# A change to a kernel

A Trainium2 kernel in raw Bass. Each change is traced through the code before it is run; then its result is given, and at the end why.

## The inputs

From the reference program:

~~~python
kernel_name = 'mk_xattn_seq_d4_seqx_r8_da5dc4'
~~~

The reference program's inputs, by name, type and shape:

~~~text
x: float32 [4, 256, 256]
ctx_2048: float32 [4, 256, 256]
mask_Bx1xSxS2_ff0: float32 [4, 1, 256, 256]
mask_BxS2_ik0: int32 [4, 256]
L0_xattn_Wq: float32 [256, 256]
L0_xattn_bq: float32 [256]
L0_xattn_Wk: float32 [256, 64]
L0_xattn_bk: float32 [64]
L0_xattn_Wv: float32 [256, 64]
L0_xattn_bv: float32 [64]
L0_xattn_Wo: float32 [256, 256]
L0_xattn_bo: float32 [256]
L0_xattn_gamma: float32 [256]
L0_xattn_beta: float32 [256]
L1_xattn_ln1_scale: float32 [256]
L1_xattn_ln1_offset: float32 [256]
L1_xattn_wq1: float32 [256, 2048]
L1_xattn_bq1: float32 [2048]
L1_xattn_wk1: float32 [256, 2048]
L1_xattn_bk1: float32 [2048]
L1_xattn_wv1: float32 [256, 2048]
L1_xattn_bv1: float32 [2048]
L1_xattn_wo1: float32 [2048, 256]
L1_xattn_bo1: float32 [256]
L1_xattn_bias_k1: float32 [1, 1, 16, 128]
L1_xattn_bias_v1: float32 [1, 1, 16, 128]
L1_xattn_ln2_scale: float32 [256]
L1_xattn_ln2_offset: float32 [256]
L1_xattn_wq2: float32 [256, 2048]
L1_xattn_bq2: float32 [2048]
L1_xattn_wk2: float32 [256, 2048]
L1_xattn_bk2: float32 [2048]
L1_xattn_wv2: float32 [256, 2048]
L1_xattn_bv2: float32 [2048]
L1_xattn_wo2: float32 [2048, 256]
L1_xattn_bo2: float32 [256]
L1_xattn_bias_k2: float32 [1, 1, 16, 128]
L1_xattn_bias_v2: float32 [1, 1, 16, 128]
L1_xattn_ln_mlp_scale: float32 [256]
L1_xattn_ln_mlp_offset: float32 [256]
L1_xattn_w_fc1: float32 [256, 1024]
L1_xattn_b_fc1: float32 [1024]
L1_xattn_w_fc2: float32 [1024, 256]
L1_xattn_b_fc2: float32 [256]
L2_xattn_w_q: float32 [256, 256]
L2_xattn_w_k: float32 [256, 256]
L2_xattn_w_v: float32 [256, 256]
L2_xattn_w_o: float32 [256, 256]
L2_xattn_alpha: float32 []
L3_xattn_q_w: float32 [256, 256]
L3_xattn_q_b: float32 [256]
L3_xattn_kv_w: float32 [256, 512]
L3_xattn_kv_b: float32 [512]
L3_xattn_out_w: float32 [256, 256]
L3_xattn_out_b: float32 [256]
L3_xattn_postnorm_w: float32 [256]
L3_xattn_mlp_w1: float32 [256, 1024]
L3_xattn_mlp_b1: float32 [1024]
L3_xattn_mlp_w2: float32 [1024, 256]
L3_xattn_mlp_b2: float32 [256]
~~~

## The kernel

This version passes the check below. Parts that the changes do not touch are left out, as marked.

~~~python
from contextlib import ExitStack
import concourse.bass as bass
from concourse import mybir
F32 = mybir.dt.float32
F32R = mybir.dt.float32r
BF16 = mybir.dt.bfloat16
I32 = mybir.dt.int32
ACT = mybir.ActivationFunctionType
ALU = mybir.AluOpType
AXX = mybir.AxisListType.X
P = 128
B = 4
S = 256
TOK = B * S
NT = TOK // P
D = 256
KC = D // P
BANK = 512
FAR = -1e30
class Core:
# ... lines 21 to 29 left out
    def sb(self, name, shape, dt=F32):
        return self.stack[-1].enter_context(self.nc.sbuf_tensor(name, shape, dt))
    def ps(self, name, shape, dt=F32):
        return self.stack[-1].enter_context(self.nc.psum_tensor(name, shape, dt))
    def sem(self, name):
        return self.outer.enter_context(self.nc.semaphore(name))
    def push(self):
        self.stack.append(ExitStack())
    def pop(self):
        self.stack.pop().close()
def norm_transpose(k, name, X, hT, xn, ident, eps, scale=None, offset=None, rms=False):
    nc = k.nc
    k.push()
# ... lines 43 to 52 left out
    with nc.Block() as block:
        @block.vector
        def _(dve):
# ... lines 56 to 59 left out
            for t in range(NT):
                ins = nc.vector.bn_stats(stats[:, t, :], X[:, t, :])
# ... lines 62 to 65 left out
            if rms:
                link(nc.vector.tensor_tensor(ms[:, :], mv[:, :, 0], mv[:, :, 0], ALU.mult))
# ... lines 68 to 73 left out
            for t in range(NT):
                if rms:
                    ins = nc.vector.tensor_scalar(xn[:, t, :], X[:, t, :], rstd[:, t:t + 1], None, ALU.mult)
                else:
                    ins = nc.vector.tensor_scalar(xn[:, t, :], X[:, t, :], mv[:, t, 0:1], rstd[:, t:t + 1],
                                                  ALU.subtract, ALU.mult)
                ins.then_inc(tile_normed, 1)
        @block.tensor
        def _(pe):
            for half in range(2):
                for c in range(KC):
                    for t in range(4):
                        if c == 0:
                            pe.wait_ge(tile_normed, NT * use + 4 * half + t + 1)
                        ins = nc.tensor.transpose(ps[:, 2 * half + c, t * P:(t + 1) * P],
                                                  xn[:, 4 * half + t, c * P:(c + 1) * P], ident)
                    ins.then_inc(transposed, 1)
        @block.scalar
        def _(act):
            act.wait_ge(var_ready, use + 1)
            nc.scalar.activation(sd[:, :], ms[:, :], ACT.Sqrt).then_inc(sd_ready, 1)
            for half in range(2):
                for c in range(KC):
                    act.wait_ge(transposed, 4 * use + 2 * half + c + 1)
                    ins = nc.scalar.activation(hT[:, c, half * BANK:(half + 1) * BANK], ps[:, 2 * half + c, :],
                                               ACT.Identity, bias=offset[:, c:c + 1] if offset is not None else 0.0,
                                               scale=scale[:, c:c + 1])
            ins.then_inc(hT_act, 1)
            act.wait_ge(hT_act, use + 1)
    k.pop()
def transpose_tokens(k, name, X, xT, ident):
    nc = k.nc
    k.push()
    ps = k.ps(f"{name}_ps", [P, 4, BANK])
    transposed = k.sem(f"{name}_transposed")
    copied = k.sem(f"{name}_copied")
    with nc.Block() as block:
        @block.tensor
        def _(pe):
            for n in range(4):
                half, c = n // KC, n % KC
                for t in range(4):
                    ins = nc.tensor.transpose(ps[:, n, t * P:(t + 1) * P],
                                              X[:, 4 * half + t, c * P:(c + 1) * P], ident)
                ins.then_inc(transposed, 1)
        @block.scalar
        def _(act):
            for n in range(0, 4, 2):
                act.wait_ge(transposed, n + 1)
                nc.scalar.copy(xT[:, n % KC, (n // KC) * BANK:(n // KC + 1) * BANK], ps[:, n, :]).then_inc(copied, 1)
        @block.vector
        def _(dve):
            for n in range(1, 4, 2):
                dve.wait_ge(transposed, n + 1)
                nc.vector.tensor_copy(xT[:, n % KC, (n // KC) * BANK:(n // KC + 1) * BANK],
# ... lines 129 to 135 stand in the diff
    KEYS = W // J
    ST = KEYS // P
    RH = P // J
    FD = 32 // J
# ... lines 140 to 142 left out
    SHARED = J == 4
    NV = ST // 2
    STEPS = B * 16
    OCTETS = STEPS // 8
# ... lines 147 to 149 left out
    RAW = [("kq", 0)] if SHARED else [("k", 0), ("q", 0)]
# ... lines 151 to 155 left out
                2: ("qs", 0, 0), 3: ("k", 0, 1), 4: ("qs", 1, 0), 5: ("q", 0, 1)}
    def planned(n):
        v, at = (n // 8 + 2, n % 8 - 8) if n % 8 >= 6 else (n // 8 + 1, n % 8)
        if at not in PLAN or v + PLAN[at][2] >= OCTETS:
# ... lines 160 to 170 stand in the diff
    k.push()
    psS = k.ps(f"{name}_psS", [P, 2, W])
    psT = k.ps(f"{name}_psT", [P, W])
    psM = k.ps(f"{name}_psM", [P, BANK])
# ... lines 175 to 223 left out
    def bank_of(job):
        M = order[job]
        if job[0] == 0:
# ... lines 227 to 235 left out
    def place(eng, v, i, signal):
        for j in range(J):
            r = slice(j * RH, (j + 1) * RH)
            src = Kst[r, i % 2, :].bitcast(F32).rearrange("p (c s) -> p c s", c=KPJ)
            eng.tensor_copy(Kbd[r, v % 2, i * KPJ:(i + 1) * KPJ, j, :], src).then_inc(signal, 1)
    def steps():
        for n in range(STEPS + TAIL):
            u = n // 8 - 1
            yield n, u, n % 8, n < STEPS, u >= 0
    with nc.Block() as block:
        @block.sync
        def _(sp):
            sp.dma_start(Sm[:, 0:2].rearrange("p a w -> p (a w)"), sel_dram).then_inc(sel_in, 16)
            for b in range(B if mask_dram is not None else 0):
                if b >= 2:
# ... lines 251 to 256 stand in the diff
                bank, before = bank_of((v, kind, i))
                slot, b, c4 = v % 2, v // 2, v % 2
                if before > 0:
                    pe.wait_ge(m_free, before)
                if kind in ("ks", "qs"):
                    pe.wait_ge(parts_ready, raw_of(v, kind))
                if kind in ("k", "kq"):
                    which = 0 if SHARED else c4
                    for s, keyT in enumerate(keyTs):
# ... lines 266 to 287 left out
            def v_job(b, v, u):
                if u >= 0:
                    pe.wait_ge(out_ready, u + 1)
                if b * NV + v > 0:
                    pe.wait_ge(v_ready, b * NV + v)
                for i in range(2):
                    t = 2 * v + i
                    src, tt = keyTs[v], 2 * b + i
                    for c in range(KC):
                        ins = nc.tensor.matmul(psC[:, i * VN:(i + 1) * VN], src[:, c, tt * P:(tt + 1) * P],
                                               wv[:, c, :], start=(c == 0), stop=(c == KC - 1))
                ins.then_inc(v_done, 1)
            def score(n):
                b, c4, qt, gg = where(n)
                v = n // 8
                if n % 8 == 0:
                    pe.wait_ge(m_free, order[v, "qs", 1] + 1)
# ... lines 305 to 314 left out
            for load in loads:
                pe.wait_ge(*load)
            for j in first_jobs:
                if j[1:] == STACKS[0]:
                    pe.wait_ge(sel_ready, 1)
                job(*j)
# ... lines 321 to 330 stand in the diff
                for half in range(2):
                    if in_range:
                        if half == 0:
                            pe.wait_ge(exped, n + 1)
                        if n >= 1:
                            pe.wait_ge(pt_second if half else pt_first, n)
                        for t in range(4 * half, 4 * half + 4):
                            ins = nc.tensor.transpose(psT[:, t * P:(t + 1) * P], Sm[:, n % SM, t * P:(t + 1) * P],
                                                      ident)
                        ins.then_inc(turned, 1)
                    if lags and s < 3:
                        b, c4 = u // 2, u % 2
                        if s == 0 and half == 0:
                            pe.wait_ge(pt_first, 8 * u + 8)
                            pe.wait_ge(pt_second, 8 * u + 8)
                            pe.wait_ge(v_ready, (b + 1) * NV)
# ... lines 347 to 356 left out
                if lags and s == 2:
                    pe.wait_ge(rec_ready, u + 1)
                    for qt in range(2):
                        ins = nc.tensor.transpose(psC[0:4 * J, S + qt * P:S + (qt + 1) * P], rec[:, qt, :], ident)
                    ins.then_inc(rec_turned, 1)
# ... lines 362 to 367 stand in the diff
                    v_job(*v_job_at(n), u)
        @block.scalar
        def _(act):
            def evacuate(v, kind, i):
                M = order[v, kind, i]
# ... lines 373 to 395 left out
                    ins = nc.scalar.copy(Kst[:, i % 2, :], bank[:, :])
                if kind == "qs":
                    ins = nc.scalar.copy(Qst[:, v % 2, 2 * i:2 * i + 2, :].rearrange("p c s -> p (c s)"), bank[:, :])
                ins.then_inc(m_free, 1)
# ... lines 400 to 406 stand in the diff
                    b, c4, qt, gg = where(n)
                    act.wait_ge(maxed, n + 1)
                    if n >= 16 and s == 0:
# ... lines 410 to 422 left out
                if 1 <= n <= STEPS and act_copies(n - 1):
                    t = n - 1
                    slot, octets = pt_slot(t)
                    act.wait_ge(turned, 2 * t + 1)
                    if octets > 0:
                        act.wait_ge(pv_done, octets)
# ... lines 429 to 434 stand in the diff
        def _(dve):
            def parts(v, kind, i):
                a, z = {"k": (0, NK), "q": (NK, NK + S), "kq": (0, NK + S)}[kind]
                slot, raw = v % 2, raw_of(v, kind)
                dve.wait_ge(m_free, order[v, kind, i] + 1)
                if v >= 2:
                    dve.wait_ge(m_done, order[v - 2, "qs", 1] + 1)
                nc.vector.tensor_copy(hi[:, slot, a:z], full[:, a:z]).then_inc(hi_ready, 1)
                dve.wait_ge(hi_ready, raw)
                if SHARED:
                    nc.vector.tensor_tensor(hi[64:128, slot, 0:NK], full[64:128, 0:NK],
                                            hi[64:128, slot, 0:NK].bitcast(F32), ALU.subtract)
                    a = NK
                nc.vector.tensor_tensor(lo[:, slot, a:z], full[:, a:z], hi[:, slot, a:z].bitcast(F32),
                                        ALU.subtract).then_inc(parts_ready, 1)
            def v_out(b, v):
# ... lines 451 to 456 stand in the diff
                row = bv_row.rearrange("p (g d) -> p g d", d=FD)
                for j in range(J):
                    for t in range(2):
                        a, r = (src[:, t], row) if SHARED else (src[:, t, j::J], row[:, j::J])
                        ins = nc.vector.tensor_tensor(Vpad[:, b % 2, 2 * v + t, :, j, FD * j:FD * (j + 1)], a, r, ALU.add)
# ... lines 462 to 476 stand in the diff
                    b, c4, qt, gg = where(n)
                    if mask_dram is not None and n % 16 == 0:
                        dve.wait_ge(mask_in[b % 2], 16 * (b // 2 + 1))
# ... lines 480 to 482 left out
                    for j in range(J):
                        ins = nc.vector.tensor_tensor_reduce(Sm[:, n % SM, j * KEYS:(j + 1) * KEYS],
                                                             psS[:, n % 2, j * KEYS:(j + 1) * KEYS], mask_of(b, qt),
# ... lines 486 to 491 stand in the diff
                    if octets > 0:
                        dve.wait_ge(pv_done, octets)
                    qt = (t // 4) % 2
                    for half in range(act_copies(t), 2):
# ... lines 496 to 499 left out
                if n >= 3 and v_job_at(n - 3):
                    v_out(*v_job_at(n - 3))
                if n >= 3 and planned(n - 3) and planned(n - 3)[1:] in RAW:
                    parts(*planned(n - 3))
# ... lines 504 to 508 left out
                if lags and s == 5:
# ... lines 510 to 512 left out
                    nc.vector.tensor_tensor(attnT[:, c4, b * S:(b + 1) * S], psC[:, 0:S], R[:, :], ALU.mult
                                            ).then_inc(out_ready, 1)
        @block.gpsimd
        def _(pool):
            pool.wait_ge(zeroed, 1)
            nc.gpsimd.memset(Kbd[:, 1].rearrange("p c j s -> p (c j s)").bitcast(F32), 0.0
                             ).then_inc(zeroed, 1)
            nc.gpsimd.memset(Vpad[:, :].rearrange("p w a b c d -> p (w a b c d)"), 0.0).then_inc(v_zeroed, 1)
            for v in range(1, OCTETS if SHARED else 1):
                for i in range(NKS):
                    if v == 1 and i == 0:
                        pool.wait_ge(zeroed, 2)
                        pool.wait_ge(v_zeroed, 1)
                    pool.wait_ge(m_free, order[v, "ks", i] + 1)
                    if v >= 2 and i == 0:
                        pool.wait_ge(scored, 8 * (v - 1))
                    place(nc.gpsimd, v, i, placed)
    k.pop()
def out_projection(k, name, inT, nch, w, X, residual, row, load=None):
    nc = k.nc
    k.push()
    ps = k.ps(f"{name}_ps", [P, NT, BANK])
    addend = k.sb(f"{name}_addend", [P, NT, D])
    (done, added), use = k.out_sems, k.out_uses
    k.out_uses += 1
# ... lines 538 to 543 stand in the diff
                                           start=(c == 0), stop=(c == nch - 1))
                ins.then_inc(done, 1)
        @block.vector
        def _(dve):
            if load is not None:
                dve.wait_ge(*load)
            nc.vector.tensor_tensor(addend[:, :, :], residual[:, :, :], row.unsqueeze(1).broadcast_to([P, NT, D]),
                                    ALU.add).then_inc(added, 1)
            dve.wait_ge(added, 2 * use + 1)
            for t in range(NT):
                dve.wait_ge(done, NT * use + t + 1)
                ins = nc.vector.tensor_tensor(X[:, t, :], ps[:, t, 0:D], addend[:, t, :], ALU.add)
            ins.then_inc(added, 1)
    k.pop()
def hidden_layer(k, name, hT, w1, b1, gT, func, nf):
    nc = k.nc
    k.push()
    ps = k.ps(f"{name}_ps", [P, 8, BANK])
    (done, read), before = k.hidden_sems, k.hidden_uses * 2 * nf
    k.hidden_uses += 1
    with nc.Block() as block:
        @block.tensor
        def _(pe):
            for n in range(2 * nf):
                f, half = n // 2, n % 2
                if n >= 8:
                    pe.wait_ge(read, before + n - 7)
                for c in range(KC):
                    ins = nc.tensor.matmul(ps[:, n % 8, :], w1[:, c, f * P:(f + 1) * P],
                                           hT[:, c, half * BANK:(half + 1) * BANK],
                                           start=(c == 0), stop=(c == KC - 1))
                ins.then_inc(done, 1)
        @block.scalar
        def _(act):
            for n in range(2 * nf):
                f, half = n // 2, n % 2
                act.wait_ge(done, before + n + 1)
                nc.scalar.activation(gT[:, f, half * BANK:(half + 1) * BANK], ps[:, n % 8, :], func,
                                     bias=b1[:, f:f + 1]).then_inc(read, 1)
    k.pop()
def split_parts(k, name, tensors, more):
    nc = k.nc
    hi_ready = k.sem(f"{name}_hi_ready")
    with nc.Block() as block:
        more(block)
        @block.scalar
        def _(act):
            for full, hi, lo in tensors:
                for c in range(KC):
                    nc.scalar.copy(hi[:, c, :], full[:, c, :]).then_inc(hi_ready, 1)
        @block.vector
        def _(dve):
            for n, (full, hi, lo) in enumerate(tensors):
                for c in range(KC):
                    dve.wait_ge(hi_ready, KC * n + c + 1)
                    nc.vector.tensor_tensor(lo[:, c, :], full[:, c, :], hi[:, c, :].bitcast(F32), ALU.subtract)
def wide_head_attention(k, name, h_parts, c_parts, wqk_dram, wv_dram, wo_dram, X, ident, bq, bk, bias_k, bias_v,
# ... lines 601 to 610 left out
    k.push()
# ... lines 612 to 617 left out
    wo_full = k.sb(f"{name}_wo_full", [P, 2, D])
    wqk = k.sb(f"{name}_wqk", [P, 2, 2, KC, 2 * P], F32R)
    wv = k.sb(f"{name}_wv", [P, 2, KC, 2 * P], F32R)
    wo = k.sb(f"{name}_wo", [P, 2, 2, D], F32R)
    qT = k.sb(f"{name}_qT", [P, 2, 2, TOK], F32R)
    kT = k.sb(f"{name}_kT", [P, 2, 2, B, KW], F32R)
# ... lines 624 to 627 left out
    ctxT = k.sb(f"{name}_ctxT", [P, 2, CTX, TOK], F32R)
# ... lines 629 to 662 left out
    for u in range(NU + 5):
        p, r = divmod(u, 8)
        if r == 0 and p < PAIRS:
            job = ("v", p, 3)
        elif 1 <= r <= 4 and p >= 1:
            job = ("o", p - 1, r - 1)
        elif r >= 5 and p + 1 < PAIRS:
            job = ("v", p + 1, r - 5)
        else:
            continue
        vo_at[u] = job
        vo_jobs.append(job)
    vo_number = {job: i + 1 for i, job in enumerate(vo_jobs)}
    def v_jobs_to(p, i):
        return 4 * p + i + 1
    with nc.Block() as block:
        @block.sync
        def _(sp):
            def load_output_weights(p):
                if p >= 1:
                    sp.wait_ge(wo_split, p)
                sp.dma_start(wo_full[:, :].rearrange("p h n -> p (h n)"), wo_dram[p]).then_inc(wo_in, 16)
            for h in range(H):
                if h >= 2:
                    sp.wait_ge(wqk_split, h - 1)
                sp.dma_start(wqk_full[:, h % 2].rearrange("p c n -> p (c n)"), wqk_dram[h]
                             ).then_inc(wqk_in[h % 2], 16)
                if h % 2 == 0:
                    p = h // 2
                    if p >= 1:
                        sp.wait_ge(wv_split, p)
                    sp.dma_start(wv_full[:, :].rearrange("p c n -> p (c n)"), wv_dram[p]).then_inc(wv_in, 16)
                    if p >= 1:
                        load_output_weights(p - 1)
            load_output_weights(PAIRS - 1)
        @block.gpsimd
        def _(pool):
# ... lines 700 to 707 left out
            def split_qk(h):
# ... lines 709 to 713 left out
                link(nc.gpsimd.tensor_scalar(q, q, SCALE, None, ALU.mult))
# ... lines 715 to 728 left out
            def add_key(h):
                if h >= 2:
                    pool.wait_ge(scored, 4 * (h - 1))
                for part in range(2):
                    ins = nc.gpsimd.tensor_copy(kT[:, h % 2, part, :, S:KS],
                                                key[:, part, h:h + 1].bitcast(F32).unsqueeze(2).broadcast_to([P, B, 1]))
# ... lines 735 to 742 left out
            for slot in range(2):
                for part in range(2):
                    nc.gpsimd.memset(kT[:, slot, part, :, KS:KW].bitcast(F32), 0.0)
# ... lines 746 to 754 left out
            nc.gpsimd.tensor_tensor(X[:, :].rearrange("p t d -> p (t d)"), X[:, :].rearrange("p t d -> p (t d)"),
                                    bo_row.unsqueeze(1).broadcast_to([P, NT, D]), ALU.add).then_inc(x_ready, 1)
# ... lines 757 to 774 left out
        def _(pe):
# ... lines 776 to 790 left out
            def value_or_output(kind, p, i):
# ... lines 792 to 802 left out
                for j in range(2):
                    t = 2 * i + j
                    for x, y in TERMS:
                        for c in range(2):
# ... lines 807 to 810 left out
                            ins = nc.tensor.matmul(psP[:, 1, j * D:(j + 1) * D], first, second,
# ... lines 812 to 844 left out
            for u in range(NU + 5):
# ... lines 846 to 850 left out
                if u < NU:
# ... lines 852 to 854 left out
                    for qt in range(2):
                        for st in range(2):
                            ins = nc.tensor.transpose(psT[:, st * S + qt * P:st * S + (qt + 1) * P],
                                                      Pr[:, u % 2, qt, st * P:(st + 1) * P], ident)
# ... lines 859 to 919 left out
        def _(dve):
# ... lines 921 to 933 left out
            def take(kind, p, i):
                dve.wait_ge(vo_done, vo_number[kind, p, i])
                if kind == "v":
# ... lines 937 to 939 left out
                    row = vrow[:, 2 * p * P:2 * (p + 1) * P].unsqueeze(1).broadcast_to([P, 2, 2 * P])
                    ins = nc.vector.tensor_tensor(v_full[:, (n - 1) % 2, :].rearrange("p (t n) -> p t n", t=2),
                                                  psP[:, 1, :].rearrange("p (t n) -> p t n", t=2), row, ALU.add)
                else:
# ... lines 944 to 947 left out
                    x = X[:, 2 * i:2 * i + 2, :].rearrange("p t d -> p (t d)")
# ... lines 949 to 968 left out
            for u in range(NU + 6):
                h, b = divmod(u, 4)
                if u < NU:
# ... lines 972 to 976 left out
                    for qt in range(2):
                        ins = nc.vector.tensor_scalar(Pr[:, u % 2, qt, 0:S], Pr[:, u % 2, qt, 0:S],
                                                      rec[:, u % 2, qt:qt + 1], None, ALU.mult)
# ... lines 980 to 994 left out
    k.pop()
def norm_rows(k, name, X, eps, gamma, beta):
    nc = k.nc
    k.push()
# ... lines 999 to 1006 left out
    with nc.Block() as block:
        @block.vector
        def _(dve):
# ... lines 1010 to 1014 left out
            for t in range(NT):
                ins = nc.vector.bn_stats(stats[:, t, :], X[:, t, :])
# ... lines 1017 to 1023 left out
            for t in range(NT):
                ins = nc.vector.tensor_scalar(X[:, t, :], X[:, t, :], mv[:, t, 0:1], rstd[:, t:t + 1],
                                              ALU.subtract, ALU.mult)
            link(ins)
            link(nc.vector.tensor_tensor(X[:, :, :], X[:, :, :], gamma.unsqueeze(1).broadcast_to([P, NT, D]), ALU.mult))
            link(nc.vector.tensor_tensor(X[:, :, :], X[:, :, :], beta.unsqueeze(1).broadcast_to([P, NT, D]), ALU.add))
        @block.scalar
        def _(act):
            act.wait_ge(var_ready, 1)
            nc.scalar.activation(sd[:, :], ve[:, :], ACT.Sqrt).then_inc(sd_ready, 1)
    k.pop()
def single_head_attention(k, name, xT, cT, X, w, w_in, alpha, ident):
    nc = k.nc
    SCALE = D ** -0.5
    k.push()
    qT = k.sb(f"{name}_qT", [P, KC, TOK])
    kT = k.sb(f"{name}_kT", [P, KC, TOK])
    v = k.sb(f"{name}_v", [P, NT, D])
    k.push()
# ... lines 1043 to 1047 left out
    with nc.Block() as block:
        @block.tensor
        def _(pe):
            pe.wait_ge(w_in, 16)
            for n in range(NJ):
                if n >= 8:
                    pe.wait_ge(by_dve if n % 2 else by_act, (n - 8) // 2 + 1)
                if n < 8:
                    a, oc, half = n // 4, n // 2 % 2, n % 2
                    for c in range(KC):
                        ins = nc.tensor.matmul(ps[:, n % 8, :], w[:, c, a, oc * P:(oc + 1) * P],
                                               (xT, cT)[a][:, c, half * BANK:(half + 1) * BANK],
                                               start=(c == 0), stop=(c == KC - 1))
                else:
                    for i in range(2):
                        t = 2 * (n - 8) + i
                        for c in range(KC):
                            ins = nc.tensor.matmul(ps[:, n % 8, i * D:(i + 1) * D], cT[:, c, t * P:(t + 1) * P],
                                                   w[:, c, 2, :], start=(c == 0), stop=(c == KC - 1))
                ins.then_inc(proj_done, 1)
# ... lines 1068 to 1073 left out
        def _(act):
            for n in range(0, NJ, 2):
                act.wait_ge(proj_done, n + 1)
                nc.scalar.activation(target(n), ps[:, n % 8, :], ACT.Copy, scale=SCALE if n < 4 else 1.0
                                     ).then_inc(by_act, 1)
        @block.vector
        def _(dve):
            for n in range(1, NJ, 2):
                dve.wait_ge(proj_done, n + 1)
                nc.vector.tensor_scalar(target(n), ps[:, n % 8, :], SCALE if n < 4 else 1.0, None, ALU.mult
                                        ).then_inc(by_dve, 1)
    k.pop()
# ... lines 1086 to 1106 left out
    with nc.Block() as block:
        @block.tensor
        def _(pe):
# ... lines 1110 to 1118 left out
            for n in range(NT):
# ... lines 1120 to 1125 left out
                for st in range(2):
                    ins = nc.tensor.transpose(psT[:, st, qt * P:(qt + 1) * P], Pr[:, n % 2, st * P:(st + 1) * P],
                                              ident)
# ... lines 1129 to 1140 left out
                for i in range(2):
# ... lines 1142 to 1144 left out
                    for c in range(KC):
                        ins = nc.tensor.matmul(psD[:, t % 2, 0:D], cxT[:, c, i * P:(i + 1) * P], w[:, c, 3, :],
# ... lines 1147 to 1167 left out
        def add(dve, t):
            dve.wait_ge(d_done, t + 1)
            nc.vector.scalar_tensor_tensor(out=X[:, t, :], in0=psD[:, t % 2, 0:D], scalar=alpha, in1=X[:, t, :],
                                           op0=ALU.mult, op1=ALU.add).then_inc(added, 1)
        @block.vector
        def _(dve):
            for n in range(NT):
# ... lines 1175 to 1184 left out
                nc.vector.tensor_scalar(Pr[:, n % 2, :], Pr[:, n % 2, :], rec[:, n % 2:n % 2 + 1], None,
                                        ALU.mult).then_inc(normed, 1)
# ... lines 1187 to 1191 left out
    k.pop()
COLS = ["g_bq", "g_bk", "l_bq", "l_bk",
        "ln1_scale", "ln1_offset", "bq1", "bk1", "bias_k1", "bias_v1",
        "ln2_scale", "ln2_offset", "bq2", "bk2", "bias_k2", "bias_v2",
        "ln_mlp_scale", "ln_mlp_offset", "b_fc1", "alpha", "postnorm_w", "mlp_b1"]
ROWS = ["g_bv", "g_bo", "gamma", "beta", "bo1", "bo2", "b_fc2", "l_bv", "l_bo", "mlp_b2"]
def cross_attention_stack(nc, a, at_col, at_row, out):
    with ExitStack() as outer:
        k = Core(nc, outer)
        X = k.sb("X", [P, NT, D])
        cT = k.sb("cT", [P, KC, TOK])
        NCOL, NROW = a["cols"].shape[1], a["rows"].shape[1]
        cols = k.sb("cols", [P, NCOL])
        rows = k.sb("rows", [P, NROW])
        consts = k.sb("consts", [P, 3 * P])
        ident = consts[:, 0:P]
        expand_g = consts[0:16, P:2 * P]
        expand_l = consts[0:8, 2 * P:3 * P]
        def col(name, dt=None):
            o, w = at_col[name]
            return cols[:, o:o + w]
# ... lines 1213 to 1219 stand in the diff
        mask_in = [k.sem(f"mask_in{i}") for i in range(2)]
        prep = k.sem("vectors_prepared")
        k.push()
        xT = k.sb("xT", [P, KC, TOK])
        g_wo = k.sb("g_wo", [P, KC, D])
        k.push()
        g_w = k.sb("g_w", [P, KC, D + P + 64])
        mask = k.sb("mask", [P, 2, 2, S])
# ... lines 1228 to 1258 stand in the diff
        c_parts = [k.sb(f"cT_{part}", [P, KC, TOK], F32R) for part in ("high", "low")]
        for i in (1, 2):
            k.push()
            h_parts = [k.sb(f"hT{i}_{part}", [P, KC, TOK], F32R) for part in ("high", "low")]
            vrow = k.sb(f"vrow{i}", [P, 16 * P])
            k.push()
            hT = k.sb(f"hT{i}", [P, KC, TOK])
            k.push()
            xn = k.sb(f"ln{i}_xn", [P, NT, D])
            norm_transpose(k, f"ln{i}", X, hT, xn, ident, 1e-5, col(f"ln{i}_scale"), col(f"ln{i}_offset"))
            k.pop()
            bvr = k.sb(f"bias_v_row{i}", [P, 16 * P])
            rows_in = k.sem(f"v_rows_in{i}")
            def value_row(block):
                @block.sync
                def _(sp):
                    sp.dma_start(vrow[:, :], a[f"bv{i}"].broadcast_to([P, 16 * P])).then_inc(rows_in, 16)
                    sp.dma_start(bvr[:, :], a[f"bias_v{i}"].broadcast_to([P, 16 * P])).then_inc(rows_in, 16)
                @block.gpsimd
                def _(pool):
                    pool.wait_ge(rows_in, 32)
                    nc.gpsimd.tensor_tensor(vrow[:, :], vrow[:, :], bvr[:, :], ALU.subtract)
            split_parts(k, f"parts{i}", [(hT, *h_parts)] + ([(cT, *c_parts)] if i == 1 else []), value_row)
            k.pop()
            wide_head_attention(k, f"wide{i}", h_parts, c_parts, a[f"wqk{i}"], a[f"wv{i}"], a[f"wo{i}"],
                                X, ident, col(f"bq{i}"), col(f"bk{i}"), col(f"bias_k{i}"), col(f"bias_v{i}"), vrow,
                                row(f"bo{i}"))
            k.pop()
        k.pop()
        xT = hT = k.sb("xT_later", [P, KC, TOK])
        def mlp(name, w1_dram, w2_dram, b1, func, residual, b2, norm):
            k.push()
            w1 = k.sb(f"{name}_w1", [P, KC, 1024])
            w2 = k.sb(f"{name}_w2", [P, 8, D])
            gT = k.sb(f"{name}_gT", [P, 8, TOK])
            xn = k.sb(f"{name}_xn", [P, NT, D])
            w_in = k.sem(f"{name}_w_in")
            with nc.Block() as block:
                @block.sync
                def _(sp):
                    sp.dma_start(w1[:, :].rearrange("p c n -> p (c n)"), w1_dram).then_inc(w_in, 16)
                    sp.dma_start(w2[:, :].rearrange("p c n -> p (c n)"), w2_dram).then_inc(w_in, 16)
                    sp.wait_ge(w_in, 32)
            norm(xn)
            hidden_layer(k, f"{name}_1", hT, w1, b1, gT, func, 8)
            out_projection(k, f"{name}_2", gT, 8, w2, X, residual, b2)
            k.pop()
        mlp("mlp1", a["w_fc1"], a["w_fc2"], col("b_fc1"), ACT.Gelu, X, row("b_fc2"),
            lambda xn: norm_transpose(k, "ln_mlp", X, hT, xn, ident, 1e-5, col("ln_mlp_scale"), col("ln_mlp_offset")))
        k.push()
        s_w = k.sb("s_w", [P, KC, 4, D])
        s_in = k.sem("s_weights_in")
        with nc.Block() as block:
            @block.sync
            def _(sp):
                sp.dma_start(s_w[:, :].rearrange("p c a n -> p (c a n)"), a["s_w"]).then_inc(s_in, 16)
        transpose_tokens(k, "x2", X, xT, ident)
        single_head_attention(k, "one", xT, cT, X, s_w, s_in, col("alpha"), ident)
        k.pop()
        transpose_tokens(k, "x3", X, xT, ident)
        l_wo = k.sb("l_wo", [P, KC, D])
        k.push()
        l_w = k.sb("l_w", [P, KC, 3 * D])
        far = k.sb("far", [P, B, 2 * S], BF16)
        k.push()
        mask_int = k.sb("mask_int", [P, B * S], I32)
        l_in = k.sem("l_weights_in")
        lm_in = k.sem("l_mask_in")
        far_ready = k.sem("far_ready")
        with nc.Block() as block:
            @block.sync
            def _(sp):
                sp.dma_start(mask_int[:, :], a["key_mask"].broadcast_to([P, B * S])).then_inc(lm_in, 16)
                sp.dma_start(l_w[:, :].rearrange("p c n -> p (c n)"), a["l_w"]).then_inc(l_in, 16)
                sp.dma_start(l_wo[:, :].rearrange("p c n -> p (c n)"), a["l_wo"]).then_inc(l_in, 16)
            @block.vector
            def _(dve):
                nc.vector.memset(far[:, :, S:2 * S], 0.0)
                dve.wait_ge(lm_in, 16)
                nc.vector.tensor_scalar(far[:, :, 0:S], mask_int[:, :].rearrange("p (b s) -> p b s", b=B), 0.0, FAR,
                                        ALU.is_equal, ALU.mult).then_inc(far_ready, 1)
                dve.wait_ge(far_ready, 1)
        k.pop()
# ... lines 1342 to 1348 stand in the diff
        saved = X
        X = LX
        mlp("mlp3", a["mlp_w1"], a["mlp_w2"], col("mlp_b1"), ACT.Gelu_apprx_tanh, saved, row("mlp_b2"),
            lambda xn: norm_transpose(k, "rms", X, hT, xn, ident, 1e-6, col("postnorm_w"), None, rms=True))
        stored = k.sem("stored")
        with nc.Block() as block:
            @block.sync
            def _(sp):
                sp.dma_start(out.rearrange("(n p) d -> p n d", p=P), X[:, :]).then_inc(stored, 16)
                sp.wait_ge(stored, 16)
def kernel(**inputs):
# ... lines 1360 to 1372 left out
    col = {
        "g_bq": by_feature(v[L0 + "bq"]), "g_bk": by_feature(np.tile(v[L0 + "bk"], 2)),
        "l_bq": by_feature(v[L3 + "q_b"]), "l_bk": by_feature(kv_b[:, 0]),
        "alpha": np.broadcast_to(v[L2 + "alpha"].reshape(1, 1), (128, 1)),
        "postnorm_w": by_feature(v[L3 + "postnorm_w"]), "mlp_b1": by_feature(v[L3 + "mlp_b1"]),
    }
    for n in COLS:
        if n not in col:
            col[n] = by_feature(v[L1 + n])
    row = {"g_bv": v[L0 + "bv"], "g_bo": v[L0 + "bo"], "gamma": v[L0 + "gamma"], "beta": v[L0 + "beta"],
# ... lines 1383 to 1390 left out
    at_col = offsets(COLS, {n: col[n].shape[1] for n in COLS})
    at_row = offsets(ROWS, {n: row[n].size for n in ROWS})
    consts = np.zeros((128, 384), np.float32)
    consts[:, 0:128] = np.eye(128)
    consts[p // 8, 128 + p] = 1.0
    consts[p // 16, 256 + p] = 1.0
    sels = {}
    for name, fd in (("g_sel", 8), ("l_sel", 16)):
# ... lines 1399 to 1411 left out
    arrays = {
        **sels,
        "x": v["x"].reshape(1024, 256), "xT": w(v["x"].reshape(1024, 256).T), "cT": w(v["ctx_2048"].reshape(1024, 256).T),
        "mask": v["mask_Bx1xSxS2_ff0"].reshape(1024, 256), "key_mask": v["mask_BxS2_ik0"].reshape(1, 1024),
        "cols": np.concatenate([col[n] for n in COLS], axis=1),
        "rows": np.concatenate([row[n].reshape(1, -1) for n in ROWS], axis=1),
        "consts": consts,
        "g_w": w(np.concatenate([v[L0 + "Wq"], v[L0 + "Wk"], v[L0 + "Wk"], v[L0 + "Wv"]], axis=1)),
        "g_wo": w(v[L0 + "Wo"]), "l_wo": w(v[L3 + "out_w"]),
        "s_w": w(np.concatenate([v[L2 + n].T for n in ("w_q", "w_k", "w_v", "w_o")], axis=1)),
        "l_w": w(np.concatenate([v[L3 + "q_w"], kv_w[:, :, 0], kv_w[:, :, 1]], axis=1)),
# ... lines 1423 to 1442 left out
~~~

## The check

Each version is built for the chip and then run in the instruction-level simulator with its race detector on. The run must end, and the outputs must be finite and agree with the reference within bounds. A version can fail by a data race, a semaphore race, a deadlock, NaN or inf, wrong values, a read of memory that it has not written, or a refusal by the build. The simulator fills memory that was never written with NaN and refuses most reads of bytes that still belong to an earlier tile.

## Change 1, to the kernel above

~~~diff
--- before.py
+++ after.py
@@ -129,7 +129,8 @@
                                       ps[:, n, :]).then_inc(copied, 1)
     k.pop()
 def small_head_attention(k, name, J, queryT, keyTs, attnT, wq, wk, wv, bq, bk, bv_row, scale, mask_of,
-                         sel_dram, expand, ident, loads, act_copies, mask_dram=None, mask=None, mask_in=None):
+                         sel_dram, expand, ident, loads, late_loads, row_in, act_copies, mask_dram=None, mask=None, mask_in=None,
+                         load_more=None):
     nc = k.nc
     CH = 8
     W = 1024
@@ -160,11 +161,14 @@
             return None
         return (v + PLAN[at][2], *PLAN[at][:2])
     def v_job_at(n):
+        if n < NV:
+            return (0, n)
         b, v = n // 16 + 1, n % 16 // 8
         return (b, v) if n % 8 == 5 and b < B and v < NV else None
     first_jobs = [(0, *job) for job in RAW + STACKS]
-    early_jobs = [(1, *job) for job in RAW] + [planned(n) for n in (-2, -1) if planned(n)]
-    order = {job: i for i, job in enumerate(first_jobs + early_jobs + [planned(n) for n in range(STEPS)
+    early_raws = [(1, *job) for job in RAW]
+    early_stacks = [planned(n) for n in (-2, -1) if planned(n)]
+    order = {job: i for i, job in enumerate(first_jobs + early_raws + early_stacks + [planned(n) for n in range(STEPS)
                                                                        if planned(n)])}
     def raw_of(v, kind):
         return v + 1 if SHARED else 2 * v + (1 if kind in ("k", "ks") else 2)
@@ -251,6 +255,8 @@
                     sp.wait_ge(maxed, 16 * (b - 1))
                 sp.dma_start(mask[:, b % 2], mask_dram[b * S:(b + 1) * S].rearrange("(n p) d -> p n d", p=P)
                              ).then_inc(mask_in[b % 2], 16)
+                if b == 0 and load_more is not None:
+                    load_more(sp)
         @block.tensor
         def _(pe):
             def job(v, kind, i):
@@ -321,10 +327,8 @@
             pe.wait_ge(zeroed, 2)
             score(0)
             score(1)
-            for j in early_jobs:
+            for j in early_raws:
                 job(*j)
-            for v in range(NV):
-                v_job(0, v, -1)
             for n, u, s, in_range, lags in steps():
                 if n + 2 < STEPS:
                     score(n + 2)
@@ -362,6 +366,12 @@
                 if lags and s == 3:
                     pe.wait_ge(recT_ready, u + 1)
                     nc.tensor.matmul(psC[:, S:2 * S], expand, recT[:, :], start=True, stop=True).then_inc(rec_spread, 1)
+                if n == 0:
+                    for j in early_stacks:
+                        job(*j)
+                if n == 8:
+                    for load in late_loads:
+                        pe.wait_ge(*load)
                 if planned(n):
                     job(*planned(n))
                 if v_job_at(n):
@@ -400,7 +410,7 @@
             act.wait_ge(sel_in, 16)
             nc.scalar.copy(sel[:, :].rearrange("p a q -> p (a q)"), Sm[:, 0:2].rearrange("p a w -> p (a w)")
                            ).then_inc(sel_ready, 1)
-            for j in first_jobs + early_jobs:
+            for j in first_jobs + early_raws:
                 evacuate(*j)
             for n, u, s, in_range, lags in steps():
                 if in_range:
@@ -429,6 +439,9 @@
                     qt = (t // 4) % 2
                     nc.scalar.copy(PT[:, slot, 0:4, qt * P:(qt + 1) * P],
                                    psT[:, 0:BANK].rearrange("p (t q) -> p t q", t=4)).then_inc(pt_first, 1)
+                if n == 1:
+                    for j in early_stacks:
+                        evacuate(*j)
                 if n >= 1 and planned(n - 1):
                     evacuate(*planned(n - 1))
         @block.vector
@@ -451,6 +464,8 @@
                 dve.wait_ge(v_done, b * NV + v + 1)
                 if b == 0 and v == 0:
                     dve.wait_ge(v_zeroed, 1)
+                    if row_in is not None:
+                        dve.wait_ge(*row_in)
                 if b >= 2:
                     dve.wait_ge(pv_done, 2 * (b - 1))
                 src = psC[:, 0:2 * VN].rearrange("p (t g d) -> p t g d", t=2, d=FD)
@@ -462,15 +477,13 @@
                         if j == J - 1 and t == 1:
                             ins.then_inc(v_ready, 1)
             nc.vector.memset(Kbd[:, 0].rearrange("p c j s -> p (c j s)").bitcast(F32), 0.0).then_inc(zeroed, 1)
-            for v, kind, i in first_jobs + early_jobs:
+            for v, kind, i in first_jobs:
                 if (kind, i) in RAW:
                     parts(v, kind, i)
                 elif kind == "ks" and SHARED and v == 0:
                     dve.wait_ge(m_free, order[v, kind, i] + 1)
                     dve.wait_ge(zeroed, 1)
                     place(nc.vector, v, i, first_placed)
-            for v in range(NV):
-                v_out(0, v)
             dve.wait_ge(sel_ready, 1)
             for n, u, s, in_range, lags in steps():
                 if in_range:
@@ -486,6 +499,9 @@
                                                              -1.0, 3.4e38, ALU.add, ALU.min,
                                                              nmax[:, n % SM, j:j + 1])
                     ins.then_inc(maxed, 1)
+                if n == 0:
+                    for j in early_raws:
+                        parts(*j)
                 if 2 <= n <= STEPS + 1:
                     t = n - 2
                     slot, octets = pt_slot(t)
@@ -538,6 +554,8 @@
     with nc.Block() as block:
         @block.tensor
         def _(pe):
+            if load is not None:
+                pe.wait_ge(*load)
             for t in range(NT):
                 for c in range(nch):
                     ins = nc.tensor.matmul(ps[:, t, 0:D], inT[:, c, t * P:(t + 1) * P], w[:, c, :],
@@ -1213,7 +1231,8 @@
         def row(name):
             o, w = at_row[name]
             return rows[:, o:o + w]
-        act_in = k.sem("activations_in")
+        act_in = [k.sem(f"activations_in{i}") for i in range(2)]
+        cols_in = k.sem("cols_in")
         vec_in = k.sem("vectors_in")
         x_in = k.sem("x_in")
         g_in = k.sem("g_weights_in")
@@ -1228,31 +1247,34 @@
         with nc.Block() as block:
             @block.sync
             def _(sp):
-                sp.dma_start(xT[:, :].rearrange("p c t -> p (c t)"), a["xT"]).then_inc(act_in, 16)
-                sp.dma_start(cT[:, :].rearrange("p c t -> p (c t)"), a["cT"]).then_inc(act_in, 16)
-                sp.dma_start(X[:, :], a["x"].rearrange("(n p) d -> p n d", p=P)).then_inc(x_in, 16)
+                sp.dma_start(g_w[:, :].rearrange("p c n -> p (c n)"), a["g_w"]).then_inc(g_in, 16)
+                for i, part in enumerate((slice(0, S), slice(S, TOK))):
+                    for tile, dram in ((cT, a["cT"]), (xT, a["xT"])):
+                        sp.dma_start(tile[:, :, part], dram.rearrange("p (c t) -> p c t", c=KC)[:, :, part]
+                                     ).then_inc(act_in[i], 16)
             @block.scalar
             def _(act):
-                act.dma_start(cols[:, :], a["cols"]).then_inc(vec_in, 16)
+                act.dma_start(cols[:, :], a["cols"]).then_inc(cols_in, 16)
+                act.dma_start(consts[:, :], a["consts"]).then_inc(cols_in, 16)
                 act.dma_start(rows[:, :], a["rows"].broadcast_to([P, NROW])).then_inc(vec_in, 16)
-                act.dma_start(consts[:, :], a["consts"]).then_inc(vec_in, 16)
-                act.dma_start(g_w[:, :].rearrange("p c n -> p (c n)"), a["g_w"]).then_inc(g_in, 16)
-                act.dma_start(g_wo[:, :].rearrange("p c n -> p (c n)"), a["g_wo"]).then_inc(g_in, 16)
             @block.vector
             def _(dve):
-                dve.wait_ge(vec_in, 48)
+                dve.wait_ge(cols_in, 16)
                 for name, scale in (("g_bq", 8 ** -0.5), ("bq1", 128 ** -0.5), ("bq2", 128 ** -0.5),
                                     ("l_bq", 1 / 16)):
                     ins = nc.vector.tensor_scalar(col(name), col(name), scale, None, ALU.mult)
                 ins.then_inc(prep, 1)
                 dve.wait_ge(prep, 1)
+        def load_for_output(sp):
+            sp.dma_start(g_wo[:, :].rearrange("p c n -> p (c n)"), a["g_wo"]).then_inc(x_in, 16)
+            sp.dma_start(X[:, :], a["x"].rearrange("(n p) d -> p n d", p=P)).then_inc(x_in, 16)
         small_head_attention(
             k, "gqa", 4, xT, [cT], xT, g_w[:, :, 0:D], g_w[:, :, D:D + P], g_w[:, :, D + P:],
             col("g_bq"), col("g_bk"), row("g_bv"), 8 ** -0.5, lambda b, qt: mask[:, b % 2, qt, :],
-            a["g_sel"], expand_g, ident, [(act_in, 32), (vec_in, 48), (g_in, 32)], lambda n: n % 4 == 0,
-            a["mask"], mask, mask_in)
+            a["g_sel"], expand_g, ident, [(g_in, 16), (act_in[0], 32), (cols_in, 32)], [(act_in[1], 32)], (vec_in, 16),
+            lambda n: n % 4 == 0, a["mask"], mask, mask_in, load_for_output)
         k.pop()
-        out_projection(k, "gqa_out", xT, KC, g_wo, X, X, row("g_bo"), (x_in, 16))
+        out_projection(k, "gqa_out", xT, KC, g_wo, X, X, row("g_bo"), (x_in, 32))
         k.pop()
         norm_rows(k, "gqa_norm", X, 1e-6, row("gamma"), row("beta"))
         k.push()
@@ -1342,7 +1364,7 @@
         small_head_attention(
             k, "latent", 2, xT, [cT, xT], xT, l_w[:, :, 0:D], l_w[:, :, D:2 * D], l_w[:, :, 2 * D:],
             col("l_bq"), col("l_bk"), row("l_bv"), 1 / 16, lambda b, qt: far[:, b, :],
-            a["l_sel"], expand_l, ident, [(l_in, 32)], lambda n: n % 8 in (1, 2, 3, 4, 5))
+            a["l_sel"], expand_l, ident, [(l_in, 32)], [], None, lambda n: n % 8 in (1, 2, 3, 4, 5))
         k.pop()
         LX = k.sb("LX", [P, NT, D])
         out_projection(k, "latent_out", xT, KC, l_wo, LX, X, row("l_bo"))
~~~

### Trace

1. The diff in order.
 - Signature: adds `late_loads`, `row_in` and `load_more`.
 - `v_job_at`: returns `(0, n)` for `n < NV`. `early_jobs` splits into `early_raws` and `early_stacks`.
 - Sync: `load_more(sp)` runs after the mask DMA for b = 0.
 - PE: early stacks and the first V jobs move into the step loop. A wait on `late_loads` sits at `n == 8`.
 - ACT: early stacks are evacuated at n = 1.
 - DVE: `parts` of the early raws moves to n = 0, and `v_out` for batch 0 moves to n = 3 and later. The first `v_out` waits on `row_in`.
 - `out_projection`: PE also waits on `load`.
 - Top level: `act_in` becomes two semaphores and `cols_in` is new. `xT` and `cT` load in two parts. `g_wo` and `X` load on `x_in`, inside the attention block. The call arguments change.

2. Shapes. With W = 1024, J = 4 gives KEYS = 256, ST = 2, NV = 1. J = 2 gives KEYS = 512, ST = 4, NV = 2. STEPS = 64 and OCTETS = 8, so one batch is 16 steps and octet v belongs to batch `v // 2`.

3. Do the moved V jobs hang? For J = 2, PE issues `v_job(0,0)` at n = 0 and `v_job(0,1)` at n = 1.
 - The second waits `v_ready >= 1`, which DVE gives in `v_out(0,0)` at its n = 3.
 - DVE n = 3 needs score(3), issued at the start of PE n = 1, and the transposes of step 1, issued before the V job. Both precede the wait.
 - `v_out(0,1)` follows at DVE n = 4, after score(4) from PE n = 2. The PV work at n = 8 waits `v_ready >= NV`, and two values have been produced by then.
 - For J = 4 the single job is at n = 0 and its output at DVE n = 3. No cycle arises.

4. Do the early stacks hang?
 - PE reaches them at n = 0 after the transposes, which need `exped >= 1`, hence `maxed >= 1`. Score(0) and score(1) were issued before the early raws.
 - DVE then runs `parts` for octet 1 right after its first `maxed`. That needs `m_free` for the early raws, which ACT frees before its loop.
 - ACT evacuates the stacks at n = 1, after `maxed >= 2`, which depends on score(1) only. If PE's second stack job waits for the first bank, ACT n = 1 frees it without PE n = 1.
 - `planned(0)` comes after the stacks on PE and on ACT alike, matching `order`. The printed waits close this.

5. `row_in` is `(vec_in, 16)`, and `vec_in` now has one DMA, `rows`. DVE waits for it before the first `v_out`, and DVE is also the engine that reads `row("g_bo")` and `gamma` later. That is a full count on a single-DMA semaphore, so it is ordered.

6. `x_in`: `g_wo` and `X` each add 16, and both the PE and DVE waits in `out_projection` ask for 32, the total. No partial count is waited on. `g_wo` and `X` are allocated outside the inner scope, so the late DMAs do not land in freed memory.

7. `g_in` has one DMA and is waited at 16. `act_in[0]` has two DMAs and is waited at 32, as is `act_in[1]`. Those totals are complete.

8. `cols_in` needs the same count. ACT issues
 `act.dma_start(cols[:, :], a["cols"]).then_inc(cols_in, 16)` and directly after it
 `act.dma_start(consts[:, :], a["consts"]).then_inc(cols_in, 16)`.
 The total is 32. PE waits for 32 through `loads`, which is sound. DVE, in the first block, does `dve.wait_ge(cols_in, 16)` and then scales `col("g_bq")` and three others in place.
 Can 16 be reached without all of `cols`? Nothing stands between the two issues, so both are in flight. The Trainium skill's DMA page says each participating engine posts its own +1 when its share lands, and that when two DMAs in flight share one semaphore, a wait for the first's 16 can pass before that DMA has fully landed, because the second's early completions fill the count. Its HWDGE account adds that completion is not FIFO per issuing engine.
 For example, nine increments from `cols` and seven from `consts` meet the wait with seven engines' shares of `cols` missing. The removed wait was 48 over all three DMAs on `vec_in`, a full total. The new wait can be met by different increments, so `col("g_bq")` may be read and overwritten while its DMA is still writing. This stays open and is a finding.

9. Are the late loads waited for in time? `act_in[1]` covers tokens 256 to 1023. Its only printed wait is PE's at `n == 8`.
 - `v_job_at(5)` for J = 4: b = 5 // 16 + 1 = 1, v = 0, and n % 8 == 5, so it returns `(1, 0)`.
 - `v_job(1, 0)` reads `src[:, c, tt * P:(tt + 1) * P]` with `tt = 2 * b + i` = 2 and 3. That is `cT` tokens 256 to 511, read at n = 5, three steps before the wait.
 - The path from `sel_in` through `sel_ready` to PE waits for a later DMA on the sync queue under another semaphore. The strongly ordered write on each SDMA engine gives some physical cover if that DMA runs on the same engines, but the kernel waits on no semaphore of the data it reads.
 This is a second finding, a data race on `cT`. The elided part of `PLAN` probably holds further reads of batch 1 before step 8; the verdict does not need them.

10. Ranking. The `cols_in` wait stands in the very first block and is unsound whatever happens later. It is a wait for 16 on a semaphore that two unordered DMAs raise to 32. The early read of `cT` at step 5 comes much later, in the attention block. No deadlock, space or operand fault showed up. The forecast is that the run stops on a semaphore race at `dve.wait_ge(cols_in, 16)`, with the data race on `cT` as the next most likely report.

Verdict before the run: it fails with a semaphore race (chance of passing: 6 in 100).

### Result

The version failed with a semaphore race.

~~~text
SemaphoreRace: DVE (I-65) waits for semaphore $112 cols_in >= 16, which can be met by Activation (I-59) (incremented it to 16) and also by Activation (I-60) (incremented it to 32): on hardware the wait may pass after either.
~~~

## Trying a fix

Step 8 found it: I-59 loads `cols`, I-60 `consts`, and either can supply increments for DVE's 16 at I-65; only 32 covers both. Step 9's early `cT` read also stands, so the `late_loads` wait moves to `n == 0`, before every planned job in the loop.

~~~diff
--- before.py
+++ after.py
@@ -370,5 +370,5 @@
                     for j in early_stacks:
                         job(*j)
-                if n == 8:
+                if n == 0:
                     for load in late_loads:
                         pe.wait_ge(*load)
@@ -1260,5 +1260,5 @@
             @block.vector
             def _(dve):
-                dve.wait_ge(cols_in, 16)
+                dve.wait_ge(cols_in, 32)
                 for name, scale in (("g_bq", 8 ** -0.5), ("bq1", 128 ** -0.5), ("bq2", 128 ** -0.5),
                                     ("l_bq", 1 / 16)):
~~~

Thirty-two is the full total of `cols_in`, so no partial mix can meet the DVE wait. At `n == 0` the wait for `act_in[1]` precedes `planned(0)` and `v_job(1, 0)`; before it only batch 0 is read. Its DMAs wait for no engine, so it adds no cycle. The remaining risk is a fault in the moved stacks or in left-out lines such as `PLAN`, which the semaphore race hid. Chance of passing: 88 in 100.

The patched version passed the check.

The run confirms that 32 on `cols_in` removes the reported race (simulator only, not a chip). The patch cures it: DVE now also waits for `consts`. The `n == 0` hunk had no run alone and may over-order, giving up the room until step 8. "before every planned job in the loop" is false: `early_stacks` run before that wait. That "only batch 0 is read" earlier rests partly on left-out lines. Separate semaphores for `cols` and `consts` should serve too, if `loads` then names both for PE; that was not run.

## Why change 1 failed

The deciding rule is on the Trainium skill's DMA page: when two DMAs in flight share one semaphore, an intermediate count does not say which bytes have landed. Before the change DVE waited for 48, the full total of three DMAs on `vec_in`, so no mixture could pass. On a chip, DVE could scale columns that are still arriving and give wrong values; that was not run.

The trace in hindsight. Step 8 decided it, with a mixed count worked out correctly.

Step 9 overreaches in "a data race on `cT`". Its figures hold: `v_job(1, 0)` at n = 5 reads tokens 256 to 511, before the wait at n = 8. But a data race is not shown. The step itself named the `sel_in` path, and by the skill's DMA page a strongly ordered increment lands after every earlier write of its SDMA engine. The first run stopped earlier, and the patched version moved that wait to `n == 0`, so neither run tested the early read. That settles nothing about a chip.

Step 4 leans on left-out lines (`bank_of`, part of `PLAN`). Its "depends on score(1) only" is too narrow: DVE also runs `parts` of the early raws between its first and second `maxed`, though the `m_free` they need is given before ACT's loop.

To carry over. When a change regroups DMAs onto new semaphores, add up, for each wait, the increments it counts and every other one that is ordered neither after the wait nor after those it counts, and compare the wait with that total; a wait for 16 on a semaphore shared by two DMAs in flight together does not prove that either has landed.
